# A change to a kernel

A Trainium2 kernel in raw Bass. Each change is traced through the code before it is run; then its result is given, and at the end why.

## The inputs

From the reference program:

~~~python
kernel_name = 'mk_flamingo_gated_d2_seqx_r4_34f6e3'
~~~

The reference program's inputs, by name, type and shape:

~~~text
x: float32 [4, 512, 512]
ctx_2048: float32 [4, 512, 512]
mask_BxSxS2_ff0: float32 [4, 512, 512]
g_xattn: float32 [2]
g_ffn: float32 [2]
L0_xattn_wq: float32 [512, 512]
L0_xattn_bq: float32 [512]
L0_xattn_wk: float32 [512, 512]
L0_xattn_bk: float32 [512]
L0_xattn_wv: float32 [512, 512]
L0_xattn_bv: float32 [512]
L0_xattn_wo: float32 [512, 512]
L0_xattn_bo: float32 [512]
L0_ffn_gate_up_packed: int32 [2816, 64]
L0_ffn_gate_up_scales: float16 [4, 2816]
L0_ffn_down_packed: int32 [512, 176]
L0_ffn_down_scales: float16 [11, 512]
L1_xattn_wq: float32 [512, 2048]
L1_xattn_wk: float32 [512, 512]
L1_xattn_wv: float32 [512, 512]
L1_xattn_wo: float32 [2048, 512]
L1_xattn_wk_ctx: float32 [512, 512]
L1_xattn_wv_ctx: float32 [512, 512]
L1_xattn_q_norm_w: float32 [128]
L1_xattn_k_norm_w: float32 [128]
L1_ffn_router_w: float32 [64, 512]
L1_ffn_w_gate: float32 [64, 512, 192]
L1_ffn_w_up: float32 [64, 512, 192]
L1_ffn_w_down: float32 [64, 192, 512]
~~~

## The kernel

This version passes the check below. Parts that the changes do not touch are left out, as marked.

~~~python
from contextlib import ExitStack
import numpy as np
import concourse.bass as bass
from concourse import mybir
ALU = mybir.AluOpType
ACT = mybir.ActivationFunctionType
AX = mybir.AxisListType
F32 = mybir.dt.float32
F32R = mybir.dt.float32r
BF16 = mybir.dt.bfloat16
F16 = mybir.dt.float16
I32 = mybir.dt.int32
U32 = mybir.dt.uint32
P = 128
B = 4
S = 512
D = 512
KC = D // P
NT = S // P
T = B * S
TILES = T // P
# ... lines 22 to 25 left out
        self.eng, self.sem, self.n = eng, sem, 0
    def restart(self):
        self.eng.sem_clear(self.sem)
        self.n = 0
# ... lines 30 to 33 left out
def wait_apart(eng, begun, sem, value):
    eng.wait_ge(begun, 1)
    eng.wait_ge(sem, value)
# ... lines 37 to 39 left out
def clear_all(eng, sems):
    numbers = sorted(sem.num for sem in sems)
    while numbers:
        first = numbers[0]
        run = [n for i, n in enumerate(numbers) if n == first + i]
        eng.sem_clear(range(first, first + len(run)))
        numbers = numbers[len(run):]
class Stage:
# ... lines 48 to 50 left out
        self.nc, self.ctx, self.name, self.sems = nc, ctx, name, []
    def sb(self, name, shape, dt):
        return self.ctx.enter_context(self.nc.sbuf_tensor(f"{self.name}_{name}", shape, dt))
    def ps(self, name, shape, dt):
        return self.ctx.enter_context(self.nc.psum_tensor(f"{self.name}_{name}", shape, dt))
    def sem(self, name):
        made = self.nc.semaphore(f"{self.name}_{name}")
        if any(word in name for word in self.OF_DMAS):
            self.kept.append(made)
            return made.__enter__()
        self.sems.append(self.ctx.enter_context(made))
        return self.sems[-1]
    def clear(self):
        def share(eng, k):
            quarter = -(-len(self.sems) // 4)
            clear_all(eng, self.sems[k * quarter:(k + 1) * quarter])
        with self.nc.Block() as block:
            @block.sync
            def _(sp):
                share(sp, 0)
            @block.scalar
            def _(act):
                share(act, 1)
            @block.vector
            def _(dve):
                share(dve, 2)
            @block.gpsimd
            def _(pool):
                share(pool, 3)
def rows(ap):
    return ap.rearrange("(t p) n -> p t n", p=P)
def row_of(ap, n, width):
    return bass.AP(tensor=ap.tensor, offset=ap.offset + n, ap=[[0, P], [1, width]])
def mm3(pe, out, lhsT, rhs, first, last, **kw):
    (lh, ll), (rh, rl) = lhsT, rhs
    pe.matmul(out, ll, rh, start=first, stop=False, **kw)
    pe.matmul(out, lh, rl, start=False, stop=False, **kw)
    return pe.matmul(out, lh, rh, start=False, stop=last, **kw)
# ... lines 89 to 104 left out
    step(dve.tensor_scalar(m["scaled"][:], x, m["sinv"][:], 127.0, ALU.mult, ALU.min))
    step(dve.tensor_scalar(m["scaled"][:], m["scaled"][:], -127.0, ROUND, ALU.max, ALU.add))
    return dve.tensor_scalar(out, m["scaled"][:], ROUND, None, ALU.subtract)
def constants(st, nc):
    c = {"ident": st.sb("ident", [P, P], F32), "identb": st.sb("identb", [P, P], BF16),
         "ones": st.sb("ones", [P, P], F32), "mhalf": st.sb("mhalf", [P, 1], F32)}
    return c
def make_constants(pool, c, made):
    pool.memset(c["ident"][:], 0.0).then_inc(made, 1)
    pool.memset(c["ones"][:], 1.0).then_inc(made, 1)
    pool.memset(c["mhalf"][:], -0.5).then_inc(made, 1)
    pool.wait_ge(made, 3)
    pool.affine_select(out=c["ident"][:], in_=c["ident"][:], compare_op=ALU.not_equal, fill=1.0, base=0,
                       pattern=[[-1, P]], channel_multiplier=1).then_inc(made, 1)
    pool.wait_ge(made, 4)
    pool.tensor_copy(c["identb"][:], c["ident"][:]).then_inc(made, 1)
CONSTS = 5
def layer0_attention(nc, d, x_out):
    with ExitStack() as ctx:
        st = Stage(nc, ctx, "a0")
        sb, ps, sem = st.sb, st.ps, st.sem
        c = constants(st, nc)
        gate = sb("gate", [P, 1], F32)
# ... lines 128 to 148 left out
        m["scaled"] = sb("scaled", [P, D], F32)
# ... lines 150 to 160 left out
        prob = sb("prob", [P, 4, S], F32)
        probT = sb("probT", [P, 2, 4 * P], F32)
        nmax = sb("nmax", [P, 4], F32)
        rsum = sb("rsum", [P, H0], F32)
        rinv = sb("rinv", [P, H0], F32)
        o = sb("o", [P, D], F32)
        qo = sb("qo", [P, D], BF16)
        oT = sb("oT", [P, KC, P], BF16)
        score, probT_ps, o_ps = bank[0:4], bank[4:6], bank[6]
# ... lines 170 to 177 left out
        batch_stored, begun = sem("batch_stored"), sem("begun")
        q_stacked = (q_stacked, sem("q_stacked_odd"))
        mask_loaded = (mask_loaded, sem("mask_loaded_odd"))
        x_src = d["x"].rearrange("b (t p) n -> b p t n", p=P)
        mask_src = d["mask"].rearrange("b (t p) n -> (b t) p n", p=P)
        ctxT_src = d["ctxT"].rearrange("b (k p) s -> b p k s", p=P)
        x_dst = x_out.rearrange("(g p) n -> g p n", p=P)
# ... lines 185 to 293 left out
                            def turn(h):
                                pe.wait_ge(expd, h + 1)
                                if h >= 2:
                                    pe.wait_ge((copied_dve, copied_act)[h % 2], h // 2)
                                for l in range(NT):
                                    mm = pe.transpose(probT_ps[h % 2][:, l * P:l * P + P],
                                                      prob[:, h % 4, l * P:l * P + P], c["ident"][:])
                                mm.then_inc(turned, 1)
                            def weigh(h):
                                pe.wait_ge((copied_dve, copied_act)[h % 2], h // 2 + 1)
                                for l in range(NT):
                                    mm = pe.matmul(o_ps[:, h * D0:h * D0 + D0], probT[:, h % 2, l * P:l * P + P],
                                                   v[:, l, h * D0:h * D0 + D0], start=(l == 0), stop=(l == NT - 1))
                                mm.then_inc(summed, 1)
# ... lines 308 to 344 left out
                        dve.tensor_scalar(diag[:], c["ident"][:], m["s"][:], None, ALU.mult).then_inc(x_quant, 1)
# ... lines 346 to 399 left out
        st = Stage(nc, ctx, "w0")
        sb, sem = st.sb, st.sem
        nat = [sb(f"nat{i}", [P, KC, D], F32) for i in range(2)]
        full = [sb(f"full{i}", [P, KC, D], F32) for i in range(2)]
# ... lines 404 to 406 left out
        amax, scale, inv = (sb(n, [P, 2, KC], F32) for n in ("amax", "scale", "inv"))
        diag = sb("diag", [P, KC, P], F32)
        loaded, made, rounded, turned, copied, spread, spread_out, split_hi, split_lo, step_dve, gated = (
            sem(n) for n in "loaded made rounded turned copied spread spread_out split_hi split_lo step_dve gated".split())
# ... lines 411 to 413 left out
            def _(sp):
                for to, of in ((nat[0], "L0_wq"), (nat[1], "L0_wo"), (full[0], "L0_wkT"), (full[1], "L0_wvT")):
                    sp.dma_start(to[:], d[of].rearrange("(k p) n -> p k n", p=P)).then_inc(loaded, 16)
                sp.dma_start(bq[:], d["L0_bq"].rearrange("(p k) -> p k", p=P)).then_inc(loaded, 16)
                sp.dma_start(bk[:], d["L0_bk"].rearrange("(p k) -> p k", p=P)).then_inc(loaded, 16)
                sp.dma_start(bv_row[:], row_of(d["L0_bv"], 0, D)).then_inc(loaded, 16)
                sp.dma_start(bo_row[:], row_of(d["L0_bo"], 0, D)).then_inc(loaded, 16)
                sp.dma_start(gate[:], row_of(d["g_xattn"], 0, 1)).then_inc(loaded, 16)
            @block.gpsimd
            def _(pool):
                make_constants(pool, c, made)
            @block.scalar
            def _(act):
                act.wait_ge(loaded, 16 * LOADS)
                act.activation(gate[:], gate[:], ACT.Tanh).then_inc(gated, 1)
                act.activation(wk[0][:], full[0][:], ACT.Copy).then_inc(split_hi, 1)
                act.activation(wv[0][:], full[1][:], ACT.Copy).then_inc(split_hi, 1)
# ... lines 431 to 461 left out
                    ds = dve.tensor_scalar(diag[:, j], c["ident"][:], scale[:, 1, j:j + 1], None, ALU.mult)
# ... lines 463 to 478 left out
SUB = 2
# ... lines 480 to 482 left out
        st = Stage(nc, ctx, "f4")
        sb, sem = st.sb, st.sem
# ... lines 485 to 491 left out
        scale = [sb(f"scale{i}", [P, I0], F16) for i in range(2)]
        code, sign = sb("code", [P, I0], I32), sb("sign", [P, I0], I32)
        over4, over6, size, half = (sb(n, [P, I0], BF16) for n in ("over4", "over6", "size", "half"))
        full = [sb(f"full{i}", [P, I0], F32) for i in range(2)]
        shift = sb("shift", [P, 1], I32)
        loaded = [sem("loaded0"), sem("loaded1")]
        shift_loaded, used, dequantised, split_hi, split_lo, step_dve = (
            sem(n) for n in "shift_loaded used dequantised split_hi split_lo step_dve".split())
# ... lines 500 to 514 left out
            def _(act):
                for n, (*_, w, to) in enumerate(work):
                    act.wait_ge(dequantised, n + 1)
                    act.activation(to[0], full[n % 2][:, 0:w], ACT.Copy).then_inc(split_hi, 1)
# ... lines 519 to 550 left out
        st = Stage(nc, ctx, "f0")
        sb, ps, sem = st.sb, st.ps, st.sem
# ... lines 553 to 556 left out
        gate = sb("gate", [P, 1], F32)
# ... lines 558 to 570 left out
        gu_ps, xT_ps, y_ps = bank[0:4], bank[4:6], bank[6:8]
# ... lines 572 to 575 left out
        loaded = [sem("loaded0"), sem("loaded1")]
        stored = [sem("stored0"), sem("stored1")]
        of_round = (normed, x_turned, x_hi, x_lo, gu_done, tanhed, h_made, h_hi, h_lo, y_done, squared,
                    var_ready, rstd_ready, ms_ready, rms_ready, y_used)
        x_src = x_in.rearrange("(n t p) d -> n p t d", p=P, t=SUB)
        x_dst = x_out.rearrange("(n t p) d -> n p t d", p=P, t=SUB)
# ... lines 582 to 646 left out
                    def turn(u):
                        for t in range(SUB):
                            pe.wait_ge(normed, u * SUB + t + 1)
                            for k in range(KC):
                                mm = pe.transpose(xT_ps[t][:, k * P:k * P + P], xn[:, t, k * P:k * P + P], c["ident"][:])
                            mm.then_inc(x_turned, 1)
# ... lines 653 to 740 left out
H1 = 16
G1 = 4
HD = 128
CTX = S
M1 = CTX + S
QK_EPS = 1e-6
SCALE1 = float(1.0 / np.sqrt(HD))
Q_CHUNKS = H1 * HD // 512
K_SELF, V_SELF, K_CTX, V_CTX = Q_CHUNKS, Q_CHUNKS + 1, Q_CHUNKS + 2, Q_CHUNKS + 3
CHUNKS = Q_CHUNKS + 4
TURNED = Q_CHUNKS + 2
def layer1_projections(nc, d, x_in, scr):
    with ExitStack() as ctx:
        st = Stage(nc, ctx, "p1")
        sb, ps, sem = st.sb, st.ps, st.sem
# ... lines 756 to 773 left out
        turned = [sb(f"turned{i}", [P, TURNED, 512], F32R) for i in range(2)]
        vs = [sb(f"vs{i}", [P, 2, 512], F32R) for i in range(2)]
        bank = [ps(f"bank{i}", [P, 512], F32) for i in range(8)]
        pr_ps, t_ps, x_ps = bank[0:4], bank[4:6], bank[6]
# ... lines 778 to 781 left out
        of_round = [s[n] for n in ("normed x_turned x_hi x_lo c_hi c_lo produced squared summed_sq ms_ready rms_ready "
                                   "rotated added scaled turned_ps t_hi t_lo v_hi v_lo var_ready rstd_ready chunk_free").split()]
        x_src = x_in.rearrange("(g p) d -> g p d", p=P)
# ... lines 785 to 787 left out
        with nc.Block() as block:
            @block.sync
            def _(sp):
                with sp.Fori(0, B) as b:
                    with sp.Fori(0, NT) as t:
                        g = b * NT + t
                        pass_wait(sp, s["passed_sp"], s["in_used"], g + 1)
                        sp.dma_start(x[:], x_src[g]).then_inc(s["x_loaded"], 16)
                        sp.dma_start(cx[:], ctxT_src[b, t]).then_inc(s["c_loaded"], 16)
# ... lines 797 to 812 left out
                                pool.tensor_tensor(roped[:, n % 2], cosed[:, n % 2], rot[:, n % 2], ALU.add).then_inc(s["added"], 1)
# ... lines 814 to 858 left out
            def _(pe):
                pe.wait_ge(s["consts_made"], CONSTS)
                with pe.Fori(0, B) as b:
                    with pe.Fori(0, NT) as t:
# ... lines 863 to 866 left out
                        def turn(n):
# ... lines 868 to 900 left out
            def _(dve):
                step = Chain(dve, s["step_dve"])
                dve.sem_inc(s["round_done"], 1)
                dve.sem_inc(s["in_used"], 1)
                with dve.Fori(0, B) as b:
                    with dve.Fori(0, NT) as t:
# ... lines 907 to 922 left out
                        for n, ch in enumerate(order):
                            dve.wait_ge(s["produced"], n + 1)
                            src = pr_ps[n % 4][:]
# ... lines 926 to 956 left out
                                    dve.tensor_tensor(rop, rop, r, ALU.mult).then_inc(s["scaled"], 1)
                            else:
# ... lines 959 to 961 left out
                                dve.sem_inc(s["chunk_free"], 1)
                                dve.wait_ge(s["rms_ready"], n_t + 1)
                                dve.tensor_tensor(rop, rop, r, ALU.mult).then_inc(s["scaled"], 1)
# ... lines 965 to 969 left out
                        dve.wait_ge(s["t_lo"], TURNED)
                        step(dve.tensor_copy(r_out[:], rr[:, 0:Q_CHUNKS]))
                        clear_all(dve, of_round)
                        dve.sem_inc(s["out_ready"], 1)
                        dve.sem_inc(s["round_done"], 1)
        st.clear()
def split_layer1_weights(nc, d, w, cosw, sinw, kw):
    with ExitStack() as ctx:
        st = Stage(nc, ctx, "w1")
        sb, sem = st.sb, st.sem
        full = [sb(f"full{i}", [P, KC, 512], F32) for i in range(2)]
        nw = sb("nw", [P, 2, HD], F32)
        nwr = sb("nwr", [P, 2, HD], F32)
        cos, sin = sb("cos", [P, NT, HD], F32), sb("sin", [P, NT, HD], F32)
        loaded = [sem("loaded0"), sem("loaded1")]
        tables_loaded, split_hi, split_lo = (sem(n) for n in "tables_loaded split_hi split_lo".split())
        src = [(d["L1_wq"], q * 512) for q in range(Q_CHUNKS)] + [
            (d[n], 0) for n in ("L1_wk", "L1_wv", "L1_wk_ctx", "L1_wv_ctx")]
        with nc.Block() as block:
            @block.sync
            def _(sp):
                for to, of in ((cos, "cos"), (sin, "sin")):
                    sp.dma_start(to[:], d[of].rearrange("(t p) n -> p t n", p=P)).then_inc(tables_loaded, 16)
                for i, n in enumerate(("L1_q_norm", "L1_k_norm")):
                    sp.dma_start(nw[:, i], row_of(d[n], 0, HD)).then_inc(tables_loaded, 16)
                    half = HD // 2
                    sp.dma_start(nwr[:, i, 0:half], row_of(d[n], half, half)).then_inc(tables_loaded, 16)
                    sp.dma_start(nwr[:, i, half:], row_of(d[n], 0, half)).then_inc(tables_loaded, 16)
                for n, (a, col) in enumerate(src):
                    if n >= 2:
                        sp.wait_ge(split_lo, n - 1)
                    sp.dma_start(full[n % 2][:], a.rearrange("(k p) n -> p k n", p=P)[:, :, col:col + 512]).then_inc(loaded[n % 2], 16)
            @block.scalar
            def _(act):
                for n in range(CHUNKS):
                    act.wait_ge(loaded[n % 2], 16 * (n // 2 + 1))
                    act.activation(w[0][:, n], full[n % 2][:], ACT.Copy).then_inc(split_hi, 1)
            @block.vector
            def _(dve):
                dve.wait_ge(tables_loaded, 8 * 16)
                dve.tensor_copy(kw[:], nw[:, 1])
                for i in range(2):
                    for table, by, to in ((cos, nw, cosw), (sin, nwr, sinw)):
                        dve.tensor_tensor(to[:, i], table[:], by[:, i:i + 1].to_broadcast([P, NT, HD]), ALU.mult)
                for n in range(CHUNKS):
                    dve.wait_ge(split_hi, n + 1)
                    dve.tensor_tensor(w[1][:, n], full[n % 2][:], w[0][:, n].bitcast(F32), ALU.subtract).then_inc(split_lo, 1)
        st.clear()
def layer1_scratch(nc):
    def pair(name, shape):
        return [nc.dram_tensor(f"{name}_{p}", shape, F32, kind="Internal").ap() for p in ("hi", "lo")]
    return {"q": pair("l1_q", (B, NT, P, Q_CHUNKS, 512)), "k": pair("l1_k", (B, P, G1, M1)),
# ... lines 1022 to 1027 stand in the diff
        sb, ps, sem = st.sb, st.ps, st.sem
        c = constants(st, nc)
# ... lines 1030 to 1291 stand in the diff
CAP = P
ROW = D + E
OUT_ROWS = T + CAP
def route(nc, d, x_in, table, out, slots):
    with ExitStack() as ctx:
        st = Stage(nc, ctx, "r1")
        sb, ps, sem = st.sb, st.ps, st.sem
        c = constants(st, nc)
        gate = sb("gate", [P, 1], F32)
        wr = sb("wr", [P, KC, E], F32)
        mhalf4 = sb("mhalf4", [P, NT], F32)
        rank = sb("rank", [P, NT], F32)
        slot_no = sb("slot_no", [E, CAP], F32)
        zeros = sb("zeros", [P, ROW], F32)
        x = [sb(f"x{i}", [P, NT, D], F32) for i in range(2)]
        tab = [sb(f"tab{i}", [P, NT, ROW], F32) for i in range(2)]
        stats, mv = sb("stats", [P, NT, 6], F32), sb("mv", [P, NT, 2], F32)
        ve, rstd = sb("ve", [P, NT], F32), sb("rstd", [P, NT], F32)
        xT = sb("xT", [P, KC, NT * P], F32)
        nmax, total, inv, gs = (sb(n, [P, NT], F32) for n in ("nmax", "total", "inv", "gs"))
        ex, score, left, key = (sb(n, [P, NT, E], F32) for n in ("ex", "score", "left", "key"))
# ... lines 1313 to 1316 left out
        x_ps = [ps(f"x_ps{i}", [P, D], F32) for i in range(NT)]
        logit_ps = ps("logit_ps", [P, NT, E], F32)
        key_ps = ps("key_ps", [E, NT * P], F32)
        slot_ps = ps("slot_ps", [P, E], F32)
        names = ("consts_made consts_loaded gated zero_stored round_done var_ready rstd_ready normed x_turned x_copied "
                 "logits_done maxed expd tab_ready keyed key_turned key_copied firsts_ready slots_turned slots_ready step_dve "
                 "passed_dve passed_sp")
        s = {n: sem(n) for n in names.split()}
        loaded = [sem("loaded0"), sem("loaded1")]
        stored = [sem("stored0"), sem("stored1")]
        of_round = [s[n] for n in ("var_ready rstd_ready normed x_turned x_copied logits_done maxed expd tab_ready "
                                   "keyed key_turned key_copied").split()]
        x_src = x_in[0:T].rearrange("(b t p) d -> b p t d", p=P, t=NT)
        t_dst = table[0:T].rearrange("(b t p) d -> b p t d", p=P, t=NT)
        with nc.Block() as block:
            @block.sync
            def _(sp):
                for to, of in ((wr[:], d["router_wT"].rearrange("(k p) e -> p k e", p=P)), (rank[:], d["rank"]),
                               (slot_no[:], bass.AP(tensor=d["slot_no"].tensor, offset=0, ap=[[0, E], [1, CAP]])),
                               (gate[:], row_of(d["g_ffn"], 1, 1))):
                    sp.dma_start(to, of).then_inc(s["consts_loaded"], 16)
                sp.wait_ge(s["consts_made"], CONSTS + 2)
                sp.dma_start(table[T:], zeros[:]).then_inc(s["zero_stored"], 16)
                sp.dma_start(out[T:], zeros[:, 0:D]).then_inc(s["zero_stored"], 16)
                with sp.Fori(0, B // 2) as n:
                    for u in range(2):
                        sp.dma_start(x[u][:], x_src[n * 2 + u]).then_inc(loaded[u], 16)
                    for u in range(2):
                        sp.wait_ge(s["tab_ready"], u + 1)
                        sp.dma_start(t_dst[n * 2 + u], tab[u][:]).then_inc(stored[u], 16)
                    pass_wait(sp, s["passed_sp"], s["round_done"], n + 1)
# ... lines 1348 to 1360 left out
            def _(act):
                act.wait_ge(s["consts_loaded"], 64)
                act.activation(gate[:], gate[:], ACT.Tanh).then_inc(s["gated"], 1)
                with act.Fori(0, B // 2) as n:
                    for u in range(2):
# ... lines 1366 to 1370 left out
                        for t in range(NT):
                            act.activation(ex[:, t], logit_ps[:, t], ACT.Exp, bias=nmax[:, t:t + 1],
                                           accum_out=total[:, t:t + 1]).then_inc(s["expd"], 1)
# ... lines 1374 to 1425 left out
                        dve.tensor_scalar(nmax[:], nmax[:], -1.0, None, ALU.mult).then_inc(s["maxed"], 1)
# ... lines 1427 to 1435 left out
                        dve.tensor_reduce(total[:], best[:], AX.X, ALU.add).then_inc(s["step_dve"], 1)
# ... lines 1437 to 1453 left out
                    dve.sem_inc(s["round_done"], 1)
# ... lines 1455 to 1469 left out
def experts(nc, d, table, out, slots):
    with ExitStack() as ctx:
        st = Stage(nc, ctx, "e1")
        sb, ps, sem = st.sb, st.ps, st.sem
# ... lines 1474 to 1484 left out
        y_ps = [ps(f"y_ps{i}", [P, D], F32) for i in range(2)]
# ... lines 1486 to 1492 left out
        with nc.Block() as block:
# ... lines 1494 to 1542 left out
            def _(pe):
                pe.wait_ge(s["consts_made"], CONSTS)
                def turn(i):
                    for k in range(KC):
                        mm = pe.transpose(x_ps[i % 2][:, k * P:k * P + P], xg[i][:, k * P:k * P + P], c["ident"][:])
                    mm.then_inc(s["x_turned"], 1)
# ... lines 1549 to 1570 left out
                dve.sem_inc(s["scaled"], 2)
# ... lines 1572 to 1599 left out
    heads = layer1_scratch(nc)
# ... lines 1601 to 1644 left out
~~~

## The check

Each version is built for the chip and then run in the instruction-level simulator with its race detector on. The run must end, and the outputs must be finite and agree with the reference within bounds. A version can fail by a data race, a semaphore race, a deadlock, NaN or inf, wrong values, a read of memory that it has not written, or a refusal by the build. The simulator fills memory that was never written with NaN and refuses most reads of bytes that still belong to an earlier tile.

## Change 1, to the kernel above

~~~diff
--- before.py
+++ after.py
@@ -1022,6 +1022,9 @@
             "v": pair("l1_v", (B, P, M1 // P, 512)),
             "r": nc.dram_tensor("l1_r", (B, NT, P, Q_CHUNKS, 4), F32, kind="Internal").ap()}
 BIG = -1e30
+HEADS1 = TILES * H1
+PAIRS1 = HEADS1 // 2
+AHEAD1 = 3
 def layer1_attention(nc, d, x_in, scr, x_out):
     with ExitStack() as ctx:
         st = Stage(nc, ctx, "a1")
@@ -1030,262 +1033,290 @@
         gate = sb("gate", [P, 1], F32)
         future = sb("future", [P, P], BF16)
         wo = [sb(f"wo{i}", [P, H1, D], F32R) for i in range(2)]
-        split_output_weight(nc, d, c, wo, future, gate)
+        raw = sb("raw", [P, 3, D], F32)
         kT = [sb(f"kT{i}", [P, G1, M1], F32R) for i in range(2)]
         v = [sb(f"v{i}", [P, M1 // P, 512], F32R) for i in range(2)]
-        qT = [[sb(f"qT{u}{i}", [P, H1, P], F32R) for i in range(2)] for u in range(2)]
+        qT = [sb(f"qT{i}", [P, 3, 4, P], F32R) for i in range(2)]
         r = sb("r", [P, 2, H1], F32)
         rs = sb("rs", [P, 2, H1], F32)
         x = sb("x", [P, 2, D], F32)
-        prob = sb("prob", [P, 2, M1], F32)
-        probT = [sb(f"probT{i}", [P, 2, M1], F32R) for i in range(2)]
-        mx, nb = sb("mx", [P, 2], F32), sb("nb", [P, 2], F32)
-        rsum, rinv = sb("rsum", [P, H1], F32), sb("rinv", [P, H1], F32)
-        o = sb("o", [P, H1 * HD], F32)
+        prob = sb("prob", [P, 4, M1], F32)
+        probT = [sb(f"probT{i}", [P, 2, M1 // P, 2, P], F32R) for i in range(2)]
+        oT = [sb(f"oT{i}", [P, 2, 2, P], F32R) for i in range(2)]
+        mx, nb, rsum, rinv = (sb(n, [P, 4], F32) for n in ("mx", "nb", "rsum", "rinv"))
         s_ps = ps("s_ps", [P, 2, M1], F32)
-        t_ps = ps("t_ps", [P, M1], F32)
-        o_ps = ps("o_ps", [P, 2, 512], F32)
-        oT = [a.rearrange("p a m -> p (a m)") for a in (probT[0][:], probT[1][:])]
-        names = ("scored maxed expd turned t_hi t_lo summed o_out scaled o_turned oT_hi oT_lo projected added "
-                 "k_loaded v_loaded round_done begun stored x_ready step_dve")
+        t_ps = [ps(f"t_ps{i}", [P, 512], F32) for i in range(2)]
+        o_ps = ps("o_ps", [P, 512], F32)
+        y_ps = ps("y_ps", [P, 512], F32)
+        names = ("consts_made gate_loaded gated wo_hi wo_lo scaled scored maxed expd inverted weighted turned t_hi t_lo "
+                 "summed o_hi o_lo projected added step_dve")
         s = {n: sem(n) for n in names.split()}
-        q_loaded = [sem("q_loaded0"), sem("q_loaded1")]
-        of_round = [s[n] for n in "scored maxed expd turned t_hi t_lo summed o_out scaled projected added".split()]
+        q_loaded = [sem(f"q_loaded{i}") for i in range(3)]
+        k_loaded = [sem(f"k_loaded{i}") for i in range(G1)]
+        v_loaded = [sem(f"v_loaded{i}") for i in range(G1)]
+        x_loaded = [sem(f"x_loaded{i}") for i in range(2)]
+        wo_loaded = [sem(f"wo_loaded{i}") for i in range(3)]
+        x_stored = [sem(f"x_stored{i}") for i in range(2)]
         x_src = x_in.rearrange("(g p) d -> g p d", p=P)
         x_dst = x_out[0:T].rearrange("(g p) d -> g p d", p=P)
-        HEADS = NT * H1
-        steps = []
-        for t in range(NT):
-            steps += [("head", t, h) for h in range(H1)] + [("o", t, 0), ("o", t, 1)]
-        heads = [k for k, (kind, *_ ) in enumerate(steps) if kind == "head"]
-        head_no = {k: n for n, k in enumerate(heads)}
-        def width(t):
-            return CTX + (t + 1) * P
+        def blocks(k):
+            return CTX // P + k // H1 % NT + 1
+        def width(k):
+            return blocks(k) * P
+        def group(k):
+            return k % H1 // (H1 // G1)
         with nc.Block() as block:
             @block.sync
             def _(sp):
-                sp.sem_inc(s["begun"], 1)
-                with sp.Fori(0, B) as b:
-                    wait_apart(sp, s["begun"], s["round_done"], b + 1)
+                def load_q(quad):
+                    tile, slot = quad // 4, quad % 3
                     for i in range(2):
-                        sp.dma_start(kT[i][:].bitcast(F32), scr["k"][i][b]).then_inc(s["k_loaded"], 16)
-                    def load_q(t):
-                        u = t % 2
-                        for i in range(2):
-                            sp.dma_start(qT[u][i][:].rearrange("p (c h) n -> p c (h n)", h=4).bitcast(F32),
-                                         scr["q"][i][b, t]).then_inc(q_loaded[u], 16)
-                        sp.dma_start(r[:, u].rearrange("p (c h) -> p c h", h=4), scr["r"][b, t]).then_inc(q_loaded[u], 16)
-                        sp.dma_start(x[:, u], x_src[b * NT + t]).then_inc(q_loaded[u], 16)
-                    load_q(0)
+                        sp.dma_start(qT[i][:, slot].rearrange("p h n -> p (h n)").bitcast(F32),
+                                     scr["q"][i][tile // NT, tile % NT][:, quad % 4]).then_inc(q_loaded[slot], 16)
+                def load_k(b, g):
                     for i in range(2):
-                        sp.dma_start(v[i][:].bitcast(F32), scr["v"][i][b]).then_inc(s["v_loaded"], 16)
-                    load_q(1)
-                    for t in range(NT):
-                        wait_apart(sp, s["begun"], s["x_ready"], b * NT + (t + 1))
-                        sp.dma_start(x_dst[b * NT + t], x[:, t % 2]).then_inc(s["stored"], 16)
-                        if t + 2 < NT:
-                            wait_apart(sp, s["begun"], s["stored"], b * (NT * 16) + (t + 1) * 16)
-                            load_q(t + 2)
+                        sp.dma_start(kT[i][:, g].bitcast(F32), scr["k"][i][b][:, g]).then_inc(k_loaded[g], 16)
+                def load_v(b, g):
+                    for i in range(2):
+                        sp.dma_start(v[i][:, :, g * P:g * P + P].bitcast(F32),
+                                     scr["v"][i][b][:, :, g * P:g * P + P]).then_inc(v_loaded[g], 16)
+                def load_x(tile):
+                    u = tile % 2
+                    sp.dma_start(r[:, u].rearrange("p (c h) -> p c h", h=4),
+                                 scr["r"][tile // NT, tile % NT]).then_inc(x_loaded[u], 16)
+                    sp.dma_start(x[:, u], x_src[tile]).then_inc(x_loaded[u], 16)
+                def load_wo(h):
+                    if h >= 3:
+                        sp.wait_ge(s["wo_lo"], h - 2)
+                    sp.dma_start(raw[:, h % 3], d["L1_wo"][h * P:h * P + P]).then_inc(wo_loaded[h % 3], 16)
+                load_q(0)
+                load_k(0, 0)
+                load_x(0)
+                load_v(0, 0)
+                load_q(1)
+                load_k(0, 1)
+                sp.dma_start(gate[:], row_of(d["g_xattn"], 1, 1)).then_inc(s["gate_loaded"], 16)
+                for h in range(3):
+                    load_wo(h)
+                load_v(0, 1)
+                load_q(2)
+                load_k(0, 2)
+                load_v(0, 2)
+                load_k(0, 3)
+                load_v(0, 3)
+                load_x(1)
+                for quad in range(TILES * 4):
+                    tile, g = quad // 4, quad % 4
+                    b = tile // NT
+                    if quad and (quad - 1) // 4 % NT == NT - 1 and (quad - 1) // 16 + 1 < B:
+                        sp.wait_ge(s["summed"], 2 * quad)
+                        load_v((quad - 1) // 16 + 1, (quad - 1) % 4)
+                    sp.wait_ge(s["scored"], 4 * quad + 4)
+                    if quad + 3 < TILES * 4:
+                        load_q(quad + 3)
+                    for h in range(3 + 4 * quad, min(7 + 4 * quad, H1)):
+                        load_wo(h)
+                    if tile % NT == NT - 1 and b + 1 < B:
+                        load_k(b + 1, g)
+                    if g == 2 and tile:
+                        sp.wait_ge(s["added"], tile)
+                        sp.dma_start(x_dst[tile - 1], x[:, (tile - 1) % 2]).then_inc(x_stored[(tile - 1) % 2], 16)
+                        if tile + 1 < TILES:
+                            sp.wait_ge(x_stored[(tile - 1) % 2], 16 * ((tile - 1) // 2 + 1))
+                            load_x(tile + 1)
+                sp.wait_ge(s["added"], TILES)
+                sp.dma_start(x_dst[TILES - 1], x[:, (TILES - 1) % 2]).then_inc(x_stored[(TILES - 1) % 2], 16)
+                for u in range(2):
+                    sp.wait_ge(x_stored[u], 16 * (TILES // 2))
             @block.gpsimd
             def _(pool):
-                pass
+                make_constants(pool, c, s["consts_made"])
+                pool.memset(future[:], 0.0).then_inc(s["consts_made"], 1)
+                pool.wait_ge(s["consts_made"], CONSTS + 1)
+                pool.affine_select(out=future[:], in_=future[:], compare_op=ALU.is_ge, fill=BIG, base=0,
+                                   pattern=[[-1, P]], channel_multiplier=1).then_inc(s["consts_made"], 1)
+                for k in range(HEADS1):
+                    w = width(k)
+                    pool.wait_ge(s["inverted"], k + 1)
+                    pool.tensor_scalar(prob[:, k % 4, 0:w], prob[:, k % 4, 0:w], rinv[:, k % 4:k % 4 + 1], 1.0,
+                                       ALU.mult, ALU.mult).then_inc(s["weighted"], 1)
             @block.scalar
             def _(act):
-                with act.Fori(0, B) as b:
-                    def exp(k):
-                        _, t, h = steps[k]
-                        n = head_no[k]
-                        w = width(t)
-                        act.wait_ge(s["maxed"], n + 1)
-                        if n >= 2:
-                            act.wait_ge(s["turned"], heads[n - 2] + 1)
-                        act.activation(prob[:, n % 2, 0:w], s_ps[:, n % 2, 0:w], ACT.Exp, bias=nb[:, n % 2:n % 2 + 1],
-                                       scale=rs[:, t % 2, h:h + 1], accum_out=rsum[:, h:h + 1]).then_inc(s["expd"], 1)
-                    def hi(k):
-                        kind, t, _ = steps[k]
-                        w = width(t) if kind == "head" else M1
-                        act.wait_ge(s["turned"], k + 1)
-                        if k >= 2:
-                            act.wait_ge(s["summed"], k - 1)
-                        act.activation(probT[0][:, k % 2, 0:w], t_ps[:, 0:w], ACT.Copy).then_inc(s["t_hi"], 1)
-                    for k in range(len(steps) + 1):
-                        if k < len(steps) and steps[k][0] == "head":
-                            exp(k)
-                        if k:
-                            hi(k - 1)
-                    act.wait_ge(s["round_done"], b + 2)
+                def exp(k):
+                    if k >= HEADS1:
+                        return
+                    w, u, h = width(k), k // H1 % 2, k % H1
+                    act.wait_ge(s["maxed"], k + 1)
+                    if k >= 4:
+                        act.wait_ge(s["turned"], 2 * (k - 4) + 2)
+                    act.activation(prob[:, k % 4, 0:w], s_ps[:, k % 2, 0:w], ACT.Exp, bias=nb[:, k % 4:k % 4 + 1],
+                                   scale=rs[:, u, h:h + 1], accum_out=rsum[:, k % 4:k % 4 + 1]).then_inc(s["expd"], 1)
+                def hi(k):
+                    pair = k // 2
+                    for i, n in ((0, 4), (1, blocks(k) - 4)):
+                        act.wait_ge(s["turned"], 2 * k + i + 1)
+                        if pair >= 2:
+                            act.wait_ge(s["summed"], pair - 1)
+                        act.activation(probT[0][:, pair % 2, i * 4:i * 4 + n, k % 2],
+                                       t_ps[i][:, 0:n * P].rearrange("p (m n) -> p m n", n=P), ACT.Copy).then_inc(s["t_hi"], 1)
+                def out_hi(pair):
+                    act.wait_ge(s["summed"], pair + 1)
+                    if pair >= 2:
+                        act.wait_ge(s["projected"], 2 * (pair - 2) + 2)
+                    act.activation(oT[0][:, pair % 2].rearrange("p h n -> p (h n)"), o_ps[:, 0:2 * P], ACT.Copy).then_inc(s["o_hi"], 1)
+                def weight_hi(h):
+                    act.wait_ge(wo_loaded[h % 3], 16 * (h // 3 + 1))
+                    act.activation(wo[0][:, h], raw[:, h % 3], ACT.Copy).then_inc(s["wo_hi"], 1)
+                act.wait_ge(s["gate_loaded"], 16)
+                act.activation(gate[:], gate[:], ACT.Tanh).then_inc(s["gated"], 1)
+                exp(0)
+                exp(1)
+                for k in range(HEADS1 + 2):
+                    if k < HEADS1:
+                        hi(k)
+                    if k % 2 and k >= 3:
+                        out_hi(k // 2 - 1)
+                    exp(k + 2)
+                    if k < H1:
+                        weight_hi(k)
             @block.tensor
             def _(pe):
-                with pe.Fori(0, B) as b:
-                    pe.wait_ge(s["k_loaded"], b * 32 + 32)
-                    def score(n):
-                        if n >= HEADS:
-                            return
-                        _, t, h = steps[heads[n]]
-                        if h == 0:
-                            pe.wait_ge(q_loaded[t % 2], b * 128 + (t // 2 + 1) * 64)
-                        if n >= 2:
-                            pe.wait_ge(s["expd"], n - 1)
-                        q = [a[:, h] for a in qT[t % 2]]
-                        g = h // (H1 // G1)
-                        mm3(pe, s_ps[:, n % 2, 0:CTX], q, [a[:, g, 0:CTX] for a in kT], True, True)
-                        w = width(t)
-                        q_hi, q_lo = q
-                        k_hi, k_lo = [a[:, g, CTX:w] for a in kT]
-                        own = s_ps[:, n % 2, CTX:w]
-                        pe.matmul(own, q_lo, k_hi, start=True, stop=False)
-                        pe.matmul(s_ps[:, n % 2, w - P:w], c["identb"][:], future[:], start=False, stop=False,
-                                  skip_group_check=True)
-                        pe.matmul(own, q_hi, k_lo, start=False, stop=False)
-                        pe.matmul(own, q_hi, k_hi, start=False, stop=True).then_inc(s["scored"], 1)
-                    def turn(k):
-                        kind, t, h = steps[k]
+                pe.wait_ge(s["consts_made"], CONSTS + 2)
+                def score(k):
+                    if k >= HEADS1:
+                        return
+                    quad, g, w = k // 4, group(k), width(k)
+                    if k % 4 == 0:
+                        pe.wait_ge(q_loaded[quad % 3], 32 * (quad // 3 + 1))
+                        if k // H1 % NT == 0:
+                            pe.wait_ge(k_loaded[g], 32 * (k // (NT * H1) + 1))
+                    if k >= 2:
+                        pe.wait_ge(s["expd"], k - 1)
+                    q_hi, q_lo = [a[:, quad % 3, k % 4] for a in qT]
+                    mm3(pe, s_ps[:, k % 2, 0:CTX], (q_hi, q_lo), [a[:, g, 0:CTX] for a in kT], True, True)
+                    k_hi, k_lo = [a[:, g, CTX:w] for a in kT]
+                    own = s_ps[:, k % 2, CTX:w]
+                    pe.matmul(own, q_lo, k_hi, start=True, stop=False)
+                    pe.matmul(s_ps[:, k % 2, w - P:w], c["identb"][:], future[:], start=False, stop=False,
+                              skip_group_check=True)
+                    pe.matmul(own, q_hi, k_lo, start=False, stop=False)
+                    pe.matmul(own, q_hi, k_hi, start=False, stop=True).then_inc(s["scored"], 1)
+                def turn(k):
+                    pe.wait_ge(s["weighted"], k + 1)
+                    for i, n in ((0, 4), (1, blocks(k) - 4)):
                         if k:
-                            pe.wait_ge(s["t_lo"], k)
-                        if kind == "head":
-                            n = head_no[k]
-                            pe.wait_ge(s["expd"], n + 1)
-                            src = [prob[:, n % 2, m * P:m * P + P] for m in range(width(t) // P)]
-                        else:
-                            pe.wait_ge(s["scaled"], t * 4 + (h + 1) * 2)
-                            src = [o[:, (h * 8 + m) * P:(h * 8 + m + 1) * P] for m in range(8)]
-                        for m, a in enumerate(src):
-                            mm = pe.transpose(t_ps[:, m * P:m * P + P], a, c["ident"][:])
+                            pe.wait_ge(s["t_lo"], 2 * (k - 1) + i + 1)
+                        for m in range(n):
+                            mm = pe.transpose(t_ps[i][:, m * P:m * P + P], prob[:, k % 4, (i * 4 + m) * P:(i * 4 + m + 1) * P],
+                                              c["ident"][:])
                         mm.then_inc(s["turned"], 1)
-                    def weigh(k):
-                        kind, t, h = steps[k]
-                        if k == 0:
-                            pe.wait_ge(s["v_loaded"], b * 32 + 32)
-                        pe.wait_ge(s["t_hi"], k + 1)
-                        pe.wait_ge(s["t_lo"], k + 1)
-                        if kind == "head":
-                            quad = t * 4 + h // 4
-                            slot = quad + t
-                            g = h // (H1 // G1)
-                            if h % 4 == 0 and slot >= 2:
-                                pe.wait_ge(s["o_out"], slot - 1)
-                            blocks = width(t) // P
-                            for m in range(blocks):
-                                mm = mm3(pe, o_ps[:, slot % 2, (h % 4) * P:(h % 4) * P + P],
-                                         [a[:, k % 2, m * P:m * P + P] for a in probT],
-                                         [a[:, m, g * P:g * P + P] for a in v], m == 0, m == blocks - 1)
-                        else:
-                            slot = t * 5 + 4
-                            if h == 0:
-                                pe.wait_ge(s["o_out"], slot - 1)
-                            for m in range(8):
-                                mm = mm3(pe, o_ps[:, slot % 2], [a[:, k % 2, m * P:m * P + P] for a in probT],
-                                         [a[:, h * 8 + m] for a in wo], h == 0 and m == 0, h == 1 and m == 7)
+                def weigh(pair, part):
+                    k, g = 2 * pair, group(2 * pair)
+                    n = blocks(k)
+                    if part == 0:
+                        if pair % 2 == 0 and k // H1 % NT == 0:
+                            pe.wait_ge(v_loaded[g], 32 * (k // (NT * H1) + 1))
+                        pe.wait_ge(s["t_hi"], 2 * k + 4)
+                        pe.wait_ge(s["t_lo"], 2 * k + 4)
+                        if pair:
+                            pe.wait_ge(s["o_lo"], pair)
+                    for m in (range(0, n // 2) if part == 0 else range(n // 2, n)):
+                        mm = mm3(pe, o_ps[:, 0:2 * P], [a[:, m, g * P:g * P + P] for a in v],
+                                 [a[:, pair % 2, m].rearrange("p h n -> p (h n)") for a in probT], m == 0, m == n - 1)
+                    if part:
                         mm.then_inc(s["summed"], 1)
-                    score(0)
-                    score(1)
-                    n = 2
-                    for k in range(len(steps)):
+                def project(pair, i):
+                    k = 2 * pair + i
+                    h = k % H1
+                    if k < H1:
+                        pe.wait_ge(s["wo_lo"], k + 1)
+                    if i == 0:
+                        pe.wait_ge(s["o_lo"], pair + 1)
+                    if h == 0 and k >= H1:
+                        pe.wait_ge(s["added"], k // H1)
+                    mm3(pe, y_ps[:], [a[:, pair % 2, i] for a in oT], [a[:, h] for a in wo], h == 0, h == H1 - 1
+                        ).then_inc(s["projected"], 1)
+                for k in range(AHEAD1):
+                    score(k)
+                for k in range(HEADS1 + 4):
+                    if k < HEADS1:
                         turn(k)
-                        if steps[k][0] == "head":
-                            score(n)
-                            n += 1
-                        if k:
-                            weigh(k - 1)
-                    weigh(len(steps) - 1)
-                    pe.wait_ge(s["round_done"], b + 2)
+                    weighed, projected = k // 2 - 1, k // 2 - 2
+                    if k % 2 == 0:
+                        if projected >= 0:
+                            project(projected, 0)
+                        if 0 <= weighed < PAIRS1:
+                            weigh(weighed, 0)
+                        score(k + AHEAD1)
+                    else:
+                        if 0 <= weighed < PAIRS1:
+                            weigh(weighed, 1)
+                        score(k + AHEAD1)
+                        if projected >= 0:
+                            project(projected, 1)
             @block.vector
             def _(dve):
                 step = Chain(dve, s["step_dve"])
-                dve.sem_inc(s["round_done"], 1)
-                with dve.Fori(0, B) as b:
-                    step.restart()
-                    def most(n):
-                        if n >= HEADS:
-                            return
-                        _, t, h = steps[heads[n]]
-                        u = t % 2
-                        if h == 0:
-                            dve.wait_ge(q_loaded[u], b * 128 + (t // 2 + 1) * 64)
-                            step(dve.tensor_scalar(rs[:, u], r[:, u], SCALE1, None, ALU.mult))
-                        dve.wait_ge(s["scored"], n + 1)
-                        if n >= 2:
-                            dve.wait_ge(s["expd"], n - 1)
-                        w = width(t)
-                        step(dve.tensor_reduce(mx[:, n % 2:n % 2 + 1], s_ps[:, n % 2, 0:w], AX.X, ALU.max))
-                        dve.tensor_scalar(nb[:, n % 2:n % 2 + 1], mx[:, n % 2:n % 2 + 1], rs[:, u, h:h + 1], -1.0,
-                                          ALU.mult, ALU.mult).then_inc(s["maxed"], 1)
-                    def lo(k):
-                        kind, t, _ = steps[k]
-                        w = width(t) if kind == "head" else M1
-                        dve.wait_ge(s["t_hi"], k + 1)
-                        dve.tensor_tensor(probT[1][:, k % 2, 0:w], t_ps[:, 0:w], probT[0][:, k % 2, 0:w].bitcast(F32),
+                def most(k):
+                    if k >= HEADS1:
+                        return
+                    tile, h, w = k // H1, k % H1, width(k)
+                    u = tile % 2
+                    if h == 0:
+                        dve.wait_ge(x_loaded[u], 32 * (tile // 2 + 1))
+                        if k:
+                            dve.wait_ge(s["expd"], k - H1)
+                        step(dve.tensor_scalar(rs[:, u], r[:, u], SCALE1, None, ALU.mult))
+                    dve.wait_ge(s["scored"], k + 1)
+                    if k >= 4:
+                        dve.wait_ge(s["expd"], k - 3)
+                    step(dve.tensor_reduce(mx[:, k % 4:k % 4 + 1], s_ps[:, k % 2, 0:w], AX.X, ALU.max))
+                    dve.tensor_scalar(nb[:, k % 4:k % 4 + 1], mx[:, k % 4:k % 4 + 1], rs[:, u, h:h + 1], -1.0,
+                                      ALU.mult, ALU.mult).then_inc(s["maxed"], 1)
+                def invert(k):
+                    if k >= HEADS1:
+                        return
+                    dve.wait_ge(s["expd"], k + 1)
+                    if k >= 4:
+                        dve.wait_ge(s["weighted"], k - 3)
+                    dve.reciprocal(rinv[:, k % 4:k % 4 + 1], rsum[:, k % 4:k % 4 + 1]).then_inc(s["inverted"], 1)
+                def lo(k):
+                    pair = k // 2
+                    for i, n in ((0, 4), (1, blocks(k) - 4)):
+                        dve.wait_ge(s["t_hi"], 2 * k + i + 1)
+                        dve.tensor_tensor(probT[1][:, pair % 2, i * 4:i * 4 + n, k % 2],
+                                          t_ps[i][:, 0:n * P].rearrange("p (m n) -> p m n", n=P),
+                                          probT[0][:, pair % 2, i * 4:i * 4 + n, k % 2].bitcast(F32),
                                           ALU.subtract).then_inc(s["t_lo"], 1)
-                    def out(t, quad):
-                        slot = t * 5 + quad
-                        last = t * (H1 + 2) + quad * 4 + 3
-                        dve.wait_ge(s["summed"], last + 1)
-                        step(dve.reciprocal(rinv[:, quad * 4:quad * 4 + 4], rsum[:, quad * 4:quad * 4 + 4]))
-                        dve.tensor_tensor(o[:, quad * 512:quad * 512 + 512].rearrange("p (h e) -> p h e", h=4),
-                                          o_ps[:, slot % 2].rearrange("p (h e) -> p h e", h=4),
-                                          rinv[:, quad * 4:quad * 4 + 4].rearrange("p (h e) -> p h e", e=1).to_broadcast([P, 4, HD]),
-                                          ALU.mult).then_inc(s["scaled"], 1)
-                        dve.wait_ge(s["scaled"], t * 4 + quad + 1)
-                        dve.sem_inc(s["o_out"], 1)
-                    def add(t):
-                        slot = t * 5 + 4
-                        dve.wait_ge(s["summed"], (t + 1) * (H1 + 2))
-                        step(dve.scalar_tensor_tensor(x[:, t % 2], o_ps[:, slot % 2], gate[:], x[:, t % 2], ALU.mult, ALU.add))
-                        dve.sem_inc(s["o_out"], 1)
-                        dve.sem_inc(s["x_ready"], 1)
-                    most(0)
-                    n = 1
-                    for k in range(len(steps)):
-                        if n < HEADS and (steps[k][0] == "head"):
-                            most(n)
-                            n += 1
-                        if k >= 2:
-                            kind, t, h = steps[k - 2]
-                            if kind == "head" and h % 4 == 3:
-                                out(t, h // 4)
-                            if kind == "o" and h == 1:
-                                add(t)
+                def out_lo(pair):
+                    dve.wait_ge(s["o_hi"], pair + 1)
+                    dve.tensor_tensor(oT[1][:, pair % 2].rearrange("p h n -> p (h n)"), o_ps[:, 0:2 * P],
+                                      oT[0][:, pair % 2].rearrange("p h n -> p (h n)").bitcast(F32),
+                                      ALU.subtract).then_inc(s["o_lo"], 1)
+                def weight_lo(h):
+                    dve.wait_ge(s["wo_hi"], h + 1)
+                    dve.tensor_tensor(wo[1][:, h], raw[:, h % 3], wo[0][:, h].bitcast(F32),
+                                      ALU.subtract).then_inc(s["wo_lo"], 1)
+                def add(tile):
+                    dve.wait_ge(s["projected"], (tile + 1) * H1)
+                    dve.scalar_tensor_tensor(x[:, tile % 2], y_ps[:], gate[:], x[:, tile % 2], ALU.mult, ALU.add).then_inc(s["added"], 1)
+                for k in range(AHEAD1):
+                    most(k)
+                invert(0)
+                invert(1)
+                dve.wait_ge(s["gated"], 1)
+                for k in range(HEADS1 + 5):
+                    tile = (k - 4) // H1 - 1
+                    if (k - 4) % H1 == 0 and tile >= 0:
+                        add(tile)
+                    if k < HEADS1:
                         lo(k)
-                    add(NT - 1)
-                    clear_all(dve, of_round)
-                    dve.wait_ge(s["stored"], b * (NT * 16) + NT * 16)
-                    dve.sem_inc(s["round_done"], 1)
-        st.clear()
-def split_output_weight(nc, d, c, wo, future, gate):
-    with ExitStack() as ctx:
-        st = Stage(nc, ctx, "wo1")
-        sb, sem = st.sb, st.sem
-        full = [sb(f"full{i}", [P, 4, D], F32) for i in range(2)]
-        loaded = [sem("loaded0"), sem("loaded1")]
-        gate_loaded, gated, split_hi, split_lo, made, filled = (sem(n) for n in "gate_loaded gated split_hi split_lo made filled".split())
-        with nc.Block() as block:
-            @block.sync
-            def _(sp):
-                sp.dma_start(gate[:], row_of(d["g_xattn"], 1, 1)).then_inc(gate_loaded, 16)
-                for n in range(4):
-                    if n >= 2:
-                        sp.wait_ge(split_lo, n - 1)
-                    sp.dma_start(full[n % 2][:], d["L1_wo"].rearrange("(h p) n -> p h n", p=P)[:, n * 4:n * 4 + 4]).then_inc(loaded[n % 2], 16)
-            @block.gpsimd
-            def _(pool):
-                make_constants(pool, c, made)
-                pool.memset(future[:], 0.0).then_inc(filled, 1)
-                pool.wait_ge(filled, 1)
-                pool.affine_select(out=future[:], in_=future[:], compare_op=ALU.is_ge, fill=BIG, base=0,
-                                   pattern=[[-1, P]], channel_multiplier=1).then_inc(filled, 1)
-            @block.scalar
-            def _(act):
-                act.wait_ge(gate_loaded, 16)
-                act.activation(gate[:], gate[:], ACT.Tanh).then_inc(gated, 1)
-                for n in range(4):
-                    act.wait_ge(loaded[n % 2], 16 * (n // 2 + 1))
-                    act.activation(wo[0][:, n * 4:n * 4 + 4], full[n % 2][:], ACT.Copy).then_inc(split_hi, 1)
-            @block.vector
-            def _(dve):
-                for n in range(4):
-                    dve.wait_ge(split_hi, n + 1)
-                    dve.tensor_tensor(wo[1][:, n * 4:n * 4 + 4], full[n % 2][:], wo[0][:, n * 4:n * 4 + 4].bitcast(F32),
-                                      ALU.subtract).then_inc(split_lo, 1)
+                    if k % 2 and 3 <= k < HEADS1 + 2:
+                        out_lo(k // 2 - 1)
+                    most(k + AHEAD1)
+                    invert(k + 2)
+                    if k < H1:
+                        weight_lo(k)
         st.clear()
 E = 64
 TOP = 8
~~~

### Trace

**Step 1, hunks in order.**
- Constants: `HEADS1` = 256, `PAIRS1` = 128, `AHEAD1` = 3.
- Buffers: `split_output_weight` goes, `raw` comes. `qT` becomes three quad slots, `prob` four slots, `probT` [P,2,8,2,P]; `oT` is new and `o` goes. `mx`, `nb`, `rsum`, `rinv` have four columns.
- PSUM: `s_ps` 4 banks, `t_ps` 1+1, `o_ps` 1, `y_ps` 1.
- Semaphores: 20 named, and 18 more for slots of DMAs. Rounds and their clears go.
- SP: unrolled over 64 quads. Pool: constants, `future`, normalisation of `prob`. ACT, PE and DVE: unrolled software pipelines. The output weight is split inside them.

**Step 2, space.** Bytes per partition: `wo` 65536, `raw` 6144, `kT` 32768, `v` 32768, `qT` 12288, `r` and `rs` 256, `x` 4096, `prob` 16384, `probT` 32768, `oT` 4096, the small four 64. That is 207168. Constants 1284, `gate` 4 and `future` 256 bring 208712. The Trainium skill's SBUF page leaves about 208 KiB, so about 4,100 remain. An outer allocation would be in left-out lines; the old set already stood near 202.5 KB. PSUM is exactly eight banks.

**Step 3, shapes.** `scr["q"][i][b,t][:, quad % 4]` is [P,512], as is `qT[i][:, slot]` flattened. `scr["k"][i][b][:, g]` is [P,1024]. The `v` slice is [P,8,128] on both sides. `blocks(k)` runs 5..8, so `turn` uses 4 blocks, then 1..4. Weighing multiplies `v` [keys, HD] by `probT` [keys, 2·128], giving O transposed [HD, 256]. `project` multiplies `oT` [HD, q] by `wo[:, h]` [HD, D], giving [q, D]. The mathematics holds, since `prob` is already divided by its sum.

**Step 4, constants.** Pool increments five times in `make_constants`, then the memset gives 6. `wait_ge(..., CONSTS + 1)` precedes the `affine_select`, which gives 7. PE waits for 7. Every value needs all increments before it, so no wait can be met early.

**Step 5, scores.** `score(k)` rewrites `s_ps` slot k%2. It waits `expd` ≥ k-1, so exp(k-2) is done. For k=2 that is expd ≥ 1. exp waits `maxed`, which follows the stepped reduce, so DVE and ACT never read those banks together. `nb` of slot k%4 waits expd ≥ k-3, meaning exp(k-4). `rs[:, u]` at tile 2, k=32, waits expd ≥ 16: tile 0 is finished.

**Step 6, does anything overwrite `prob`, `rsum` or `rinv` early?** exp(4) waits turned ≥ 2, so turn(0) is complete. That turn waited weighted 1, which waited inverted 1, which waited expd 1. The chain covers the Pool write and the DVE read of `rsum`. `invert(4)` waits weighted ≥ 1 before it reuses `rinv` column 0. Pool reads SBUF only, with a [P,1] scalar and an immediate, which is legal.

**Step 7, transposes.** turn(k), half i, waits t_lo ≥ 2(k-1)+i+1, exactly lo(k-1) of the same bank. hi waits `turned` and lo waits `t_hi`, so three engines take each bank in turn. hi on pair 2 waits summed ≥ 1, which frees `probT` slot 0. weigh(pair) waits 2k+4 = 4·pair+4 of both t_hi and t_lo: both heads, both halves.

**Step 8, `o_ps`, `oT`, `y_ps`.** weigh(pair,0) waits o_lo ≥ pair, so the previous pair is read by both engines. out_hi(2) waits projected ≥ 2, both heads of pair 0. `y_ps` is started at h=0 and accumulates alone in its bank; the PSUM page says `first_mm` clears only the written bank. The next tile's h=0 waits added ≥ k//16. For k=16 this is 1, from add(0). The `o_ps` group is open across `score`, which writes other banks.

**Step 9, does the pipeline close on itself?** Steady iteration k:
- PE turn(k) needs invert(k), DVE trip k-2, and lo(k-1), DVE trip k-1.
- score(k+3) needs exp(k+1), ACT trip k-1.
- exp(k+2) needs most(k+2), DVE trip k-1, and turn(k-2).
- most(k+3) needs score(k+3) of this trip; invert(k+2) needs exp(k+2) of this trip.
- out_hi(k//2-1) at odd k needs weigh(...,1), which PE issues before its score. out_lo follows, one trip before project.

The same-trip edges listed above run PE to ACT to DVE, with no return. At the start, score(2) waits expd ≥ 1: exp(0) needs most(0) only. add(0) falls at DVE k=20 and needs projected 16, PE trip 19. PE trip 20 waits for it only in project, after turn(20), which needs DVE trip 19. It closes.

**Step 10, SP.** load_q(quad+3) reuses slot quad%3 after scored ≥ 4·quad+4. At quad 0 it precedes load_wo(3..6); the last of these needs wo_lo ≥ 4, DVE trip 3, where scores reach 6 and quad 1 is present. load_k(1,0) comes at quad 12 after scored 52. load_v(1,0) comes at quad 13 after summed 26, pairs 0..25, so group 0 of batch 0 is over. PE reaches trip 53 with score(56), quad 14, issued at SP quad 11. At quad 16 summed 32 needs PE trip 65; score(64) uses quad 16 (loaded at 13) and k_loaded[0] ≥ 64. v_loaded[0] ≥ 64 is first needed at trip 66. No cycle appears.

**Step 11, DMA semaphores.** The DMA page warns that two loads in flight on one semaphore can meet a wait between them. Here q, k and v waits ask for both DMAs (32·n), and the next load of that slot is issued only after a result later than that wait. `x_loaded` is likewise gated by `added`. `wo_loaded[h % 3]` is gated by `wo_lo` ≥ h-2. `x[:, u]` is reloaded after its store's full count, and `r[:, u]` after add, which follows the stepped `rs`.

**Step 12, tails.** ACT ends at k=257 with out_hi(127). DVE does out_lo(127) at 257 and add(15) at 260. PE ends at 259 with project(127,1), head 255. SP waits 16·8 on each `x_stored`, and each gets eight stores. The unused "scaled" is harmless. `Stage.OF_DMAS` is left out; all the new DMA names carry "loaded" or "stored", as the old ones did. `gate` is read after `gated`.

**Step 13, weighing.** No fault was found. The riskiest new access is Pool's in-place write to `prob`. It is closed by `pool.wait_ge(s["inverted"], k + 1)` before it, by `pe.wait_ge(s["weighted"], k + 1)` after it, and by ACT's wait on `turned`. The remaining doubt is space, through left-out outer allocations, and unprinted semaphore limits. The forecast is a pass.

Verdict before the run: it passes the check (chance of passing: 83 in 100).

### Result

The version passed the check. It also gave the right result on a Trainium2 chip.

## Why change 1 passed

A near version deadlocked:

~~~text
DeadlockException: Deadlock detected!
simulate(): machine quiescent with 17 timeline(s) still parked — deadlock:
  core 0 I-16343: parked on SemWait { wait: SyncWait { sync_type: semaphore, id: 229, ant_name: Some("a1_scored"), wait_mode: sem_ge_imm, wait_value: Some(13), wait_reg: None }, receive_overhead_ns: 11 }
  core 0 I-4237: parked on SemWait { wait: SyncWait { sync_type: semaphore, id: 227, ant_name: Some("a1_wo_lo"), wait_mode: sem_ge_imm, wait_value: Some(10), wait_reg: None }, receive_overhead_ns: 0 }
[cut]
~~~

From that version to this one:

~~~diff
--- before.py
+++ after.py
@@ -1106,6 +1106,4 @@
                 load_v(0, 3)
                 load_x(1)
-                for h in range(3, H1):
-                    load_wo(h)
                 for quad in range(TILES * 4):
                     tile, g = quad // 4, quad % 4
@@ -1117,4 +1115,6 @@
                     if quad + 3 < TILES * 4:
                         load_q(quad + 3)
+                    for h in range(3 + 4 * quad, min(7 + 4 * quad, H1)):
+                        load_wo(h)
                     if tile % NT == NT - 1 and b + 1 < B:
                         load_k(b + 1, g)
~~~

The pass rests on the order of SP's queue. `load_wo(h)` waits for `wo_lo` at `h - 2`, and the same queue issues `load_q`, without which PE cannot score.

In the near version all thirteen remaining `load_wo` calls stood before the quad loop. Its message shows a wait for `a1_wo_lo` at 10, which is `load_wo(12)`, and one for `a1_scored` at 13. The latter is likely DVE's `most(12)`; the message names no engines.

The printed code closes the cycle. `wo_lo` reaches 10 with `weight_lo(9)`, which follows `most(9 + AHEAD1)` = `most(12)` in the same DVE trip. `score(12)` needs `q_loaded[0]` at 64, hence `load_q(3)`, which stood behind `load_wo(12)`.

In this version `for h in range(3 + 4 * quad, min(7 + 4 * quad, H1)):` follows `load_q(quad + 3)`. At quads 0 to 2 the last weight needs `wo_lo` ≥ 4·quad+4, from DVE trip 4·quad+3. `most(4*quad + 6)` comes before it and belongs to quad+1, already requested. Quad 3 has only `load_wo(15)`, which needs `wo_lo` ≥ 13, from DVE trip 12 after `most(15)`, a head of quad 3 itself. `load_wo(12)` now falls at quad 2, after `load_q(5)`. The deciding rule comes from the code: a wait must not precede, on its own queue, a load that the awaited increment depends on.

The trace in hindsight. The forecast was right. Step 10 decided it: it placed `load_q(quad+3)` before `load_wo(3..6)`, took `wo_lo ≥ 4` to DVE trip 3 and found scores up to 6 with quad 1 present. It worked only quad 0; the same sum holds for quads 1 and 2, and quad 3, with one load, needs less. Step 9 closed the PE, ACT and DVE cycle.



Step 2 rested partly on left-out outer allocations, step 12 on the unprinted `OF_DMAS`, and step 13 kept semaphore limits open. The build and the run settle space, the semaphore count and the end of the run for this version. Step 13 ranked Pool's in-place write to `prob` as the riskiest access; the near run shows the order of SP's queue was the fragile place.

To carry over. When weight loads with reuse waits are merged into a queue that also feeds the main pipeline, trace each wait to its increment through the other engines' program order, and check that no load needed on that path stands behind the wait.
